# A change to a kernel

A Trainium2 kernel in Tile. Each change is traced through the code before it is run; then its result is given, and at the end why.

## The inputs

From the reference program:

~~~python
kernel_name = 'mk_adaln_ffn_d1_seqx_r4_50c2d7'
_drawn_inputs = setup_inputs
def setup_inputs(seed: int=0):
    np.random.seed(seed)
    _w = jnp.asarray
    def _rec_inputs():
        import jax
        import jax.numpy as jnp
        _rk = jax.random.key(seed)
        x = -1.394e-06 + 0.9999 * jax.random.normal(jax.random.fold_in(_rk, 1), (16, 256, 512), jnp.float32)
        _lenS = 256 - jax.random.randint(jax.random.fold_in(_rk, 7), (16,), 0, max(1, 256 // 4) + 1, jnp.int32)
        _lenS2 = 256 - jax.random.randint(jax.random.fold_in(_rk, 8), (16,), 0, max(1, 256 // 4) + 1, jnp.int32)
        cond_2048 = -0.00499425 + 1.0058 * jax.random.normal(jax.random.fold_in(_rk, 11), (16, 512), jnp.float32)
        return (x, cond_2048)
    x, cond_2048 = _rec_inputs()
    def _L0_cond_setup():
        import jax, jax.numpy as jnp
        import numpy as np
        B, T, D = (16, 128, 512)
        key = jax.random.key(seed)
        k0, k1, k2, k3 = jax.random.split(key, 4)
        scale = 1.0 / np.sqrt(D)
        return {'initial_state': jax.random.normal(k0, (B, D), jnp.float32), 'inputs': jax.random.normal(k1, (B, T, D), jnp.float32), 'W_ih': jax.random.normal(k2, (D, 3 * D), jnp.float32) * scale, 'W_hh': jax.random.normal(k3, (D, 3 * D), jnp.float32) * scale, 'b_ih': jnp.zeros((3 * D,), jnp.float32), 'b_hh': jnp.zeros((3 * D,), jnp.float32)}
    _L0_cond_all = _L0_cond_setup()
    _L0_cond_in = {k: v for k, v in _L0_cond_all.items() if k in ('W_ih', 'W_hh', 'b_ih', 'b_hh')}
    del _L0_cond_all
    def _L0_ffn_setup():
        import jax, jax.numpy as jnp
        import numpy as np
        NUM_EXPERTS = 16
        C = 1.0
        key = jax.random.key(seed)
        k1, k2, k3 = jax.random.split(key, 3)
        b, s, h = (4, 512, 512)
        return {'x': jax.random.normal(k1, (b, s, h), dtype=jnp.float32), 'router_w': jax.random.normal(k2, (h, NUM_EXPERTS), dtype=jnp.float32) * 0.02, 'router_b': jnp.zeros((NUM_EXPERTS,), dtype=jnp.float32), 'expert_w': jax.random.normal(k3, (h, h), dtype=jnp.float32) * 0.02, 'expert_b': jnp.zeros((h,), dtype=jnp.float32)}
    _L0_ffn_all = _L0_ffn_setup()
    _L0_ffn_in = {k: v for k, v in _L0_ffn_all.items() if k in ('router_w', 'router_b', 'expert_w', 'expert_b')}
    del _L0_ffn_all
    return {'x': x, 'cond_2048': cond_2048, 'L0_cond_W_ih': _L0_cond_in['W_ih'], 'L0_cond_W_hh': _L0_cond_in['W_hh'], 'L0_cond_b_ih': _L0_cond_in['b_ih'], 'L0_cond_b_hh': _L0_cond_in['b_hh'], 'L0_ffn_router_w': _L0_ffn_in['router_w'], 'L0_ffn_router_b': _L0_ffn_in['router_b'], 'L0_ffn_expert_w': _L0_ffn_in['expert_w'], 'L0_ffn_expert_b': _L0_ffn_in['expert_b']}
def setup_inputs(seed=0):
    import zlib
    import numpy as np
    out = dict(_drawn_inputs(seed))
    spreads = {'L0_cond_b_ih': (0.0, 0.8),
     'L0_cond_b_hh': (0.0, 0.8),
     'L0_ffn_router_b': (0.0, 0.8),
     'L0_ffn_expert_b': (0.0, 0.718)}
    factors = {'cond_2048': 8.0, 'L0_cond_W_hh': 4.561, 'L0_ffn_router_w': 3.627}
    for name, (base, spread) in spreads.items():
        noise = np.random.default_rng([zlib.crc32(name.encode()), seed]).standard_normal(out[name].shape)
        drawn = base * np.exp(spread * noise) if base else spread * noise
        out[name] = jnp.asarray(drawn.astype(out[name].dtype))
    for name, factor in factors.items():
        out[name] = (out[name] * factor).astype(out[name].dtype)
    return out
~~~

## The kernel

This version passes the check below. Parts that the changes do not touch are left out, as marked.

~~~python
from contextlib import ExitStack
import concourse.bass as bass
import concourse.tile as tile
from concourse import mybir
from concourse.masks import make_identity
from concourse._compat import with_exitstack
F32 = mybir.dt.float32
BF16 = mybir.dt.bfloat16
F16 = mybir.dt.float16
I32 = mybir.dt.int32
AF = mybir.ActivationFunctionType
ALU = mybir.AluOpType
AX = mybir.AxisListType
@with_exitstack
def kernel_body(
    ctx: ExitStack,
    tc: tile.TileContext,
    x: bass.AP,
    cond: bass.AP,
    w_ih: bass.AP,
    w_hh: bass.AP,
    b_ih: bass.AP,
# ... lines 23 to 28 left out
):
    nc = tc.nc
    B, T, D = x.shape
    E = router_w.shape[1]
    P = 128
    QD = 32
    KC = D // P
    TG = P // B
    NG = T // TG
    TOPK = min(B * T // E, B * T)
    const = ctx.enter_context(tc.tile_pool(name="const", bufs=1))
    xs = const.tile([P, NG, D], F32, name="xs")
    ht = const.tile([P, NG, KC, P], F32, name="ht")
    HD = D // 2
    ewr = const.tile([P, KC, E + D], F32, name="ewr")
    wih = const.tile([P, KC, 3, D], F32, name="wih")
    lg = const.tile([P, E, NG], F32, name="lg")
    eb = const.tile([P, D], F32, name="eb")
    tot = const.tile([P, NG], F32, name="tot")
    QG = NG * E // P
    GH = P // E
    NQ = T // 4
    N_EARLY = 10
    HEAD_FILL, PLACE = 2, 122
    ident = const.tile([P, P], F32, name="ident")
    same_f = const.tile([P, P], F32, name="same_f")
    same_h = const.tile([P, P], F16, name="same_h")
    row_of = const.tile([P, GH], F32, name="row_of")
    ones_b = const.tile([P, B], F32, name="ones_b")
    zero = xs[:, NG - 1, D - P // 2 :].bitcast(BF16)
    nc.gpsimd.memset(zero, 0.0)
    make_identity(nc, ident)
    def make_masks():
        nc.gpsimd.memset(ones_b, 1.0)
        shift = GH.bit_length() - 1
        at = xs[:, 10, 0:3].bitcast(I32)
        nc.gpsimd.iota(at[:, 0:1], pattern=[[0, 1]], base=0, channel_multiplier=1)
        nc.vector.tensor_single_scalar(at[:, 1:2], at[:, 0:1], shift, ALU.logical_shift_right)
        nc.vector.tensor_single_scalar(at[:, 2:3], at[:, 0:1], GH - 1, ALU.bitwise_and)
        at_f = xs[:, 11, 0:3]
        nc.vector.tensor_copy(at_f, at)
        to_i = xs[:, 11, P : 3 * P].bitcast(I32).rearrange("p (o e h) -> p o e h", o=2, h=GH)
        nc.gpsimd.iota(to_i[:, 0, :, :], pattern=[[1, E], [0, GH]], base=0, channel_multiplier=0)
        nc.gpsimd.iota(to_i[:, 1, :, :], pattern=[[0, E], [1, GH]], base=0, channel_multiplier=0)
        to = xs[:, 10, P : 3 * P].rearrange("p (o n) -> p o n", o=2)
        nc.vector.tensor_copy(to, to_i.rearrange("p o e h -> p o (e h)"))
        nc.vector.tensor_scalar(same_f, to[:, 0, :], at_f[:, 1:2], None, ALU.is_equal)
        nc.vector.tensor_copy(same_h, same_f)
        nc.vector.tensor_scalar(row_of, to[:, 1, 0:GH], at_f[:, 2:3], None, ALU.is_equal)
    def begin_sums(bank):
        n = bank.shape[-1]
        nc.tensor.matmul(
            bank, zero, zero[:, 0:E].unsqueeze(1).to_broadcast([P, n // E, E]), start=True, stop=True
        )
    early_groups = list(range(N_EARLY))
    late_groups = [g for g in range(NG) if g not in early_groups]
    AHEAD = 6
    RING = NG - 5
    LATE_X = N_EARLY + 6
    def wide(g):
        return ht[:, g, :, :].rearrange("p k d -> p (k d)")
    ps_m = ctx.enter_context(tc.tile_pool(name="ps_m", bufs=2, space=bass.MemoryType.PSUM))
    ps_x = ctx.enter_context(tc.tile_pool(name="ps_x", bufs=1, space=bass.MemoryType.PSUM))
    def late_part(g, pe, k, cols):
        for j in range(KC):
            q = slice(QD * j, QD * (j + 1))
            nc.tensor.matmul(
                pe[q, cols],
                ht[:, g, k, q],
                ewr[:, k, E:][:, cols],
                start=False,
                stop=(k == KC - 1),
                tile_position=(0, QD * j),
                skip_group_check=True,
            )
    whole, halves_d = slice(0, D), [slice(0, HD), slice(HD, D)]
    lo, hi = halves_d
    pairs = [(g, g + 1) for g in range(N_EARLY, NG - 4, 2)]
    pool_of = [(ps_x, "x0"), (ps_x, "x1"), (ps_m, "pe"), (ps_m, "pe")]
    gated = []
    def new_bank(i, which):
        pool, tag = pool_of[2 * (i % 2) + which]
        return pool.tile([P, D], F32, name=tag, tag=tag)
# ... lines 112 to 114 left out
    N_SETS = 3
    def set_of(ap):
        return [ap[:, HD * m : HD * (m + 1)].rearrange("p (k n) -> p k n", k=2) for m in range(4)]
    homes = [10, 12, 14, 2, 4]
    made = [set_of(xs[:, g : g + 2, :].rearrange("p g d -> p (g d)")) for g in homes]
    made += [set_of(room[:, 8 * HD + 4 * HD * i :]) for i in range(N_SETS)]
    parted = [room[:, 8 * HD + 4 * HD * N_SETS + HD * i :][:, 0:HD] for i in range(2)]
    parted.append(room[:, 11 * HD + 4 * HD * N_SETS :][:, 0:HD])
    eb_d = room[:, 10 * HD + 4 * HD * N_SETS :][:, 0:HD]
    def expert_block(h, cols):
        return ewr[:, 2 * h : 2 * h + 2, E:][:, :, cols]
    def mix(i):
        b11, b12, b21, b22 = (expert_block(h, cols) for h in range(2) for cols in (lo, hi))
        one, other = ((b12, b11), (b22, mixed[0]), (b22, b12), (b21, mixed[1]))[i]
        nc.vector.tensor_tensor(mixed[i], one, other, ALU.subtract)
    def state_block(g, h):
        return ht[:, g, 2 * h : 2 * h + 2, :]
    def make(i, m):
        g, g_ = pairs[i]
        a11, a12, a21, a22 = (state_block(at, h) for at in (g, g_) for h in range(2))
        s1, s2, s3, s4 = made[i]
        dst, one, other, op = (
            (s1, a21, a22, ALU.add),
            (s2, s1, a11, ALU.subtract),
            (s3, a11, a21, ALU.subtract),
            (s4, a12, s2, ALU.subtract),
        )[m]
        nc.vector.tensor_tensor(dst, one, other, op)
    banks_of = {}
    def bank_of(i, which):
        if (i, which) not in banks_of:
            banks_of[i, which] = new_bank(i, which)
        return banks_of[i, which]
    def region(i, name):
        which, half = {"a": (0, lo), "d": (0, lo), "e": (0, hi), "b": (1, lo), "c": (1, hi)}[name]
        return bank_of(i, which)[:, half]
    def preset_a(i):
        nc.scalar.copy(region(i, "a"), eb[:, lo])
    def preset_e(i):
        nc.scalar.copy(region(i, "e"), eb_d)
    def copy_of(i, dst, src):
        to = region(i, dst)
        nc.scalar.copy(to, region(i, src))
    ready = [g for g in early_groups if g not in range(2, 6)] + [2, 3, 4, 5]
    unsummed = []
    def drain(i, names):
        g, g_ = pairs[i]
        part = parted[i]
        for name in names:
            if name == "e":
                nc.scalar.copy(part, region(i, "e"))
                continue
            at, cols = {"a": (g, lo), "c": (g, hi), "d": (g_, lo), "b": (g_, hi)}[name]
            to = wide(at)[:, cols]
            if cols == lo or not gated:
                nc.scalar.copy(to, region(i, name))
                if cols == hi:
                    unsummed.append((at, part))
            else:
                nc.vector.tensor_tensor(to, region(i, name), part, ALU.add)
                ready.append(at)
    def add_part():
        at, part = unsummed.pop(0)
        nc.vector.tensor_tensor(wide(at)[:, hi], wide(at)[:, hi], part, ALU.add)
        ready.append(at)
    in_turn = (0, 1, 3, 2)
    while_x = [(i, m) for i in range(len(homes)) for m in in_turn]
    ahead = [(i, m) for i in range(len(homes), len(pairs)) for m in in_turn]
    def load_tokens(g):
        nc.sync.dma_start(out=xs[:, g, :], in_=x[:, g * TG : (g + 1) * TG, :])
    def extra():
        if ahead and not (unsummed and len(ahead) % 2):
            make(*ahead.pop(0))
        elif unsummed:
            add_part()
    last_sums = {}
    last_items = [(g, whole) for g in range(NG - 4, NG - 1)] + [(NG - 1, lo), (NG - 1, hi)]
    def end_of(i):
        drain(i, "db")
        if i + 2 < len(pairs):
            preset_a(i + 2)
            preset_e(i + 2)
        else:
            rest = last_items[2:4] if i + 2 == len(pairs) else last_items[4:]
            later.extend((lambda n=n: new_bank(i, n), item) for n, item in enumerate(rest))
    later = []
    def preset_last():
        bank, (g, cols) = later.pop(0)
        pe = bank()
        nc.scalar.copy(pe[:, cols], eb[:, cols])
        last_sums[g, cols.start] = pe
    def after(n, i):
        if n == 1:
            copy_of(i, "b", "a")
        elif n == 2:
            drain(i, "a")
        elif n == 3:
            drain(i, "c")
        elif n == 4:
            end_of(i)
        elif n == 5:
            drain(i, "e")
        elif n == 6:
            copy_of(i, "c", "b")
        else:
            copy_of(i, "d", "b")
            if i < len(homes):
                for g in range(homes[i], homes[i] + 2):
                    load_tokens(g)
    todo = []
    by_hand = [True]
    def catch_up():
        while todo:
            n, i = todo[0]
            del todo[0]
            after(n, i)
    def expert_product(n, i):
        g, g_ = pairs[i]
        s1, s2, s3, s4 = made[i]
        name, lhs, rhs = {
            1: ("a", state_block(g, 0), expert_block(0, lo)),
            2: ("a", state_block(g, 1), expert_block(1, lo)),
            3: ("c", s4, expert_block(1, hi)),
            4: ("d", state_block(g_, 1), mixed[3]),
            5: ("e", s1, mixed[0]),
            6: ("b", s2, mixed[1]),
            7: ("b", s3, mixed[2]),
        }[n]
        dst = region(i, name)
        for k in range(2):
            at = 0
            while at < HD:
                n_cols = HD - at if left[0] > 1 else min(P, HD - at)
                part = slice(at, at + n_cols)
                for j in range(KC):
                    q = slice(QD * j, QD * (j + 1))
                    nc.tensor.matmul(
                        dst[q, part],
                        lhs[:, k, q],
                        rhs[:, k, part],
                        start=False,
                        stop=(k == 1),
                        tile_position=(0, QD * j),
                        skip_group_check=True,
                    )
                at += n_cols
                left[0] -= n_cols // P
                if k == 1 and at == HD:
                    todo.append((n, i))
                    if not by_hand:
                        catch_up()
                yield
    def last_product(item, ks=range(KC)):
        g, cols = last_items[item]
        pe = last_sums[g, cols.start]
        for k in ks:
            late_part(g, pe, k, cols)
            if k == KC - 1:
                apply, send = gated
                apply(g, cols, pe[:, cols])
                send(g, cols)
            yield
    def late_parts():
        for n in (1, 5, 2, 6):
            yield from expert_product(n, 0)
        for i in range(len(pairs)):
            if i + 1 < len(pairs):
                for n, of in ((1, i + 1), (3, i), (7, i), (5, i + 1), (4, i), (2, i + 1), (6, i + 1)):
                    yield from expert_product(n, of)
            else:
                yield from last_product(0, range(0, 1))
                yield from expert_product(3, i)
                yield from expert_product(7, i)
                preset_last()
                yield from last_product(0, range(1, 2))
                yield from expert_product(4, i)
                preset_last()
        yield from last_product(0, range(2, KC))
        for item in range(1, len(last_items)):
            while later:
                preset_last()
            yield from last_product(item)
    parts = late_parts()
    left = [0]
    def expert_for(halves):
        left[0] += halves
        while left[0] > 0:
            next(parts)
    with (
        tc.tile_pool(name="wts", bufs=1) as wts,
        tc.tile_pool(name="xa", bufs=1) as xap,
        tc.tile_pool(name="xT", bufs=2) as xtp,
        tc.tile_pool(name="gates", bufs=1) as gp,
        tc.tile_pool(name="states", bufs=1) as sp,
        tc.tile_pool(name="ps_g", bufs=1, space=bass.MemoryType.PSUM) as ps_g,
    ):
        hs = sp.tile([P, KC, 2 * TG + 1, B], F32, name="hs")
        def slot(s):
            return 1 + (s - 1) % (2 * TG) if s else 0
        whh = wts.tile([P, KC, 3, D], F32, name="whh")
        bias = wts.tile([P, 4, P], F32, name="bias")
        ring = xs[:, RING:, :].rearrange("p g d -> p (g d)")[:, 0 : AHEAD * 3 * P].rearrange(
            "p (s g d) -> p s g d", g=3, d=P
        )
        W2 = 3 * D // 2
        C2 = 3 * P // 2
        spare = xs[:, RING:, :].rearrange("p g d -> p (g d)")[:, AHEAD * 3 * P : AHEAD * 3 * P + C2]
        t_flat = xs[:, RING - 9 : RING, :].rearrange("p g d -> p (g d)").rearrange(
            "p (t k n) -> p t k n", t=3, n=W2
        )
        t1, t2, nt4 = (t_flat[:, i] for i in range(3))
        sums = xs[:, RING - 10, :].rearrange("p (i m n) -> p i m n", i=4, m=2)
        rb = wts.tile([P, E], F32, name="rb")
        b_raw = xs[0:2, 3:6, :]
        b_n = xs[0:1, 6, :]
        c0 = xs[0:B, 7, :]
        ones = wts.tile([2, QD], F32, name="ones")
        nc.vector.memset(ones, 1.0)
        r_bank, n_bank, z_bank, l_bank = (ps_g.tile([P, D], F32, name=f"gates{i}") for i in range(4))
        x_bank0, x_bank1 = (ps_x.tile([P, D], F32, name=f"x{i}", tag=f"x{i}") for i in range(2))
# ... lines 335 to 337 left out
        def quadrant(j, m=QD):
            return slice(QD * j, QD * j + m)
        def columns(ap, j):
            return ap.rearrange("p (c j i) -> p j c i", j=KC, i=QD)[:, j]
        xT = {}
        def load_xa(g, xa, j, qs):
            for o in range(2):
                q = QD * j + B * o
                qs[o].dma_start(
                    out=xa[q : q + B],
                    in_=x[:, g * TG + o : (g + 1) * TG : 2, j * P : (j + 1) * P],
                )
        def load_x(g, j, s):
            cols = slice(j * P, (j + 1) * P)
            nc.gpsimd.tensor_copy(xs[0:1, g, cols][:, 0:1], hs[0:1, 0, slot(s), 0:1])
            nc.sync.dma_start(out=xs[:, g, cols], in_=x[:, g * TG : (g + 1) * TG, cols])
        def new_xa():
            return xap.tile([P, TG // 2, P], F32, name="xa")
        def turn_x(g, xa, pairs=slice(0, TG // 2)):
            if g not in xT:
                xT[g] = xtp.tile([P, TG // 2, P], F32, name="xt")
            nc.vector.transpose(
                xT[g][:, pairs, :].rearrange("p q (c r) -> p q c r", c=KC),
                xa[:, pairs, :].rearrange("p q (i c) -> p q c i", c=KC),
            )
        queues = (nc.sync, nc.scalar)
        ET = mybir.EngineType
        dummy = gp.tile([1, 1], F32, name="dummy")
        with tc.manual_schedule(engines={ET.SP, ET.Activation, ET.Pool}):
            def load_gate(gate, queue, ks=slice(0, KC)):
                queue.dma_start(
                    out=whh[:, ks, gate, :],
                    in_=w_hh[:, gate * D : (gate + 1) * D].rearrange("(c p) n -> p c n", c=KC)[:, ks, :],
                )
            def load_k(k, queue, cols):
                queue.dma_start(
                    out=wih[:, k].rearrange("p g d -> p (g d)")[:, cols],
                    in_=w_ih.rearrange("(p c) n -> p c n", c=KC)[:, k, cols],
                )
            half_k, third_k = 3 * D // 2, 2 * D
            nc.gpsimd.dma_start(out=c0, in_=cond)
            nc.sync.dma_start(out=xs[:, 0, :], in_=x[:, 0:TG, :])
            for k, at in enumerate((third_k, half_k, half_k, third_k)):
                load_k(k, nc.scalar, slice(0, at))
                if k == KC - 1:
                    nc.sync.dma_start(out=xs[:, 1, :], in_=x[:, TG : 2 * TG, :])
                load_k(k, nc.sync, slice(at, 3 * D))
            for gate in (0, 2, 1):
                for queue, ks in ((nc.scalar, slice(0, KC // 2)), (nc.sync, slice(KC // 2, KC))):
                    load_gate(gate, queue, ks)
            xa_next = new_xa()
            for c in range(KC):
                load_xa(2, xa_next, c, (nc.sync, nc.sync))
            nc.scalar.activation(dummy, ones[0:1, 0:1], AF.Sigmoid)
            for dst, src in (
                (b_raw[0:1], b_ih.rearrange("(o g d) -> o g d", o=1, d=D)),
                (b_raw[1:2], b_hh.rearrange("(o g d) -> o g d", o=1, d=D)),
                (b_n, b_hh[2 * D :].rearrange("(o d) -> o d", o=1)),
            ):
                nc.gpsimd.dma_start(out=dst, in_=src)
        def load_expert(part, s):
            first = (rb if part > KC else eb if part == KC else ewr[:, part])[0:1, 0:1]
            nc.gpsimd.tensor_copy(first, hs[0:1, 0, slot(s), 0:1])
            if part > KC:
                nc.sync.dma_start(out=rb, in_=router_b.rearrange("(o e) -> o e", o=1).to_broadcast([P, E]))
            elif part == KC:
                nc.sync.dma_start(out=eb, in_=expert_b.rearrange("(o d) -> o d", o=1).to_broadcast([P, D]))
            else:
                rows = slice(P * part, P * (part + 1))
                nc.sync.dma_start(out=ewr[:, part, 0:E], in_=router_w[rows, :])
                nc.sync.dma_start(out=ewr[:, part, E:], in_=expert_w[rows, :])
        def biases(bank):
            for i, rows in enumerate((b_raw[:, 0, :], b_raw[:, 1, :], b_raw[0:1, 2, :], b_n)):
                for j in range(KC):
                    nc.tensor.matmul(
                        bank[quadrant(j), P * i : P * (i + 1)],
                        ones[0 : rows.shape[0]],
                        columns(rows, j),
                        start=False,
                        stop=True,
                        tile_position=(0, QD * j),
                        skip_group_check=True,
                    )
        turned = gp.tile([P, P], F32, name="nT")
        def of_step(ap, odd):
            return ap.rearrange("p (c q b) -> p c q b", q=2, b=B)[:, :, odd, :]
        def gather(g, k):
            n = TG - 1 if g == NG - 1 else TG
            at = slot(g * TG + 1)
            nc.scalar.copy(
                ht[:, g, k, :].rearrange("p (b t) -> p b t", t=TG)[:, :, 0:n],
                hs[:, k, at : at + n, :].rearrange("p t b -> p b t"),
            )
        def logits(pl, ks, groups=range(KC), t=slice(0, TG)):
            by_t = lambda ap: ap.rearrange("p (b t) -> p b t", t=TG)[:, :, t]
            for k in ks:
                for g in groups:
                    q = quadrant(g % KC, E)
                    n = slice(0, P) if t == slice(0, TG) else None
                    nc.tensor.matmul(
                        pl[q, n] if n else by_t(pl[q]),
                        ewr[:, k, 0:E],
                        ht[:, g, k, n] if n else by_t(ht[:, g, k, :]),
                        start=False,
                        stop=(k == KC - 1),
                        tile_position=(0, QD * (g % KC)),
# ... lines 444 to 459 left out
        def less_max(h, pl):
            l = gp.tile([P, KC, QD], F32, name="l")
            nc.vector.transpose(l.rearrange("p c e -> p (c e)"), pl)
            nc.vector.tensor_tensor(
                l[:, :, 0:E], l[:, :, 0:E], rb.unsqueeze(1).to_broadcast([P, KC, E]), ALU.add
            )
            mx = gp.tile([P, KC], F32, name="mx")
            nc.vector.tensor_reduce(mx, l[:, :, 0:E], AX.X, ALU.max)
            nc.vector.tensor_tensor(
                lg[:, :, KC * h : KC * (h + 1)],
                l[:, :, 0:E].rearrange("p c e -> p e c"),
                mx.unsqueeze(1).to_broadcast([P, E, KC]),
                ALU.subtract,
            )
        def softmax(gs, stage):
            w = lg[:, :, gs]
            if stage == 0:
                nc.scalar.activation(w, w, AF.Exp)
            elif stage == 1:
                nc.vector.tensor_reduce(tot[:, gs], w.rearrange("p e g -> p g e"), AX.X, ALU.add)
            elif stage == 2:
                nc.vector.reciprocal(tot[:, gs], tot[:, gs])
            else:
                n = gs.stop - gs.start
                nc.vector.tensor_tensor(w, w, tot[:, gs].unsqueeze(1).to_broadcast([P, E, n]), ALU.mult)
        pes = {}
        def expert_begin(g):
            pes[g] = ps_m.tile([P, D], F32, name="pe", tag="pe")
            nc.scalar.copy(pes[g], eb)
        def expert(g, k, cols):
            for j in range(KC):
                nc.tensor.matmul(
                    pes[g][quadrant(j), cols],
                    ht[:, g, k, quadrant(j)],
                    ewr[:, k, E:][:, cols],
                    start=False,
                    stop=(k == KC - 1),
                    tile_position=(0, QD * j),
                    skip_group_check=True,
                )
        def expert_done(g, half):
            d = slice(HD * half, HD * (half + 1))
            nc.vector.tensor_copy(wide(g)[:, d], pes[g][:, d])
        def preset_first(p):
            nc.scalar.copy(rr[p % 2], ring[:, p % AHEAD, 0, :])
        def preset_rest(p):
            nc.scalar.copy(hn[p % 2], bias[:, 3, :])
            if p % (KC * TG // 2) == TG + 1:
                nc.scalar.copy(
                    lgt.rearrange("p (c e) -> p c e", e=QD),
                    zero.rearrange("p (c e) -> p c e", c=KC),
                )
            nc.scalar.copy(zz[p % 2], ring[:, p % AHEAD, 1, :])
        def x_part(p, k, bank, gates=slice(0, 3), start=True):
            g, pair = divmod(p, TG // 2)
            lhs = xT[g][:, pair, QD * k : QD * (k + 1)]
            at = slice(P * gates.start, P * gates.stop)
            for j in range(KC):
                nc.tensor.matmul(
                    bank[quadrant(j), at],
                    lhs,
                    columns(wih[:, k, gates, :].rearrange("p g d -> p (g d)"), j),
                    start=start and k == 0,
                    stop=(k == KC - 1),
                    tile_position=(0, QD * j),
                    skip_group_check=True,
                )
        def x_done(p, bank):
            nc.vector.tensor_tensor(
                ring[:, p % AHEAD, :, :], bank[:, 0 : 3 * P].rearrange("p (g d) -> p g d", d=P), bias[:, 0:3, :], ALU.add
            )
# ... lines 531 to 535 left out
        e_sum = l_bank[:, P : P + C2]
        def mixes(part, ks=slice(0, 2)):
            half = lambda h, cols: wih[:, 2 * h : 2 * h + 2].rearrange("p k g d -> p k (g d)")[:, :, cols]
            (b11, b12), (b21, b22) = ([half(h, cols) for cols in (low, high)] for h in range(2))
            dst, one, other = ((t1, b12, b11), (t2, b22, t1), (b12, b22, b12), (nt4, b21, t2))[part]
            nc.vector.tensor_tensor(dst[:, ks], one[:, ks], other[:, ks], ALU.subtract)
        def x_sums(g):
            of = xT[g].rearrange("p (m o) d -> p m o d", o=2)
            a11, a12, a21, a22 = (of[:, :, o, P // 2 * h : P // 2 * (h + 1)] for o in range(2) for h in range(2))
            s1, s2, s3, s4 = (sums[:, i] for i in range(4))
            nc.vector.tensor_tensor(s1, a21, a22, ALU.add)
            nc.vector.tensor_tensor(s2, s1, a11, ALU.subtract)
            nc.vector.tensor_tensor(s3, a11, a21, ALU.subtract)
            nc.vector.tensor_tensor(s4, a12, s2, ALU.subtract)
        def x_of(quad, o, h):
            g, m = divmod(quad, 2)
            return xT[g][:, 2 * m + o, P // 2 * h : P // 2 * (h + 1)]
        def x_product(i, quad, parts=((0, C2),)):
            s_of = lambda n: sums[:, n - 1, quad % 2]
            at = lambda h, cols: [flat(2 * h + k)[:, cols] for k in range(2)]
            of = lambda t: [t[:, k] for k in range(2)]
            dst, lhs, rows = {
                1: lambda: (a_sum, x_of(quad, 0, 0), at(0, low)),
                2: lambda: (a_sum, x_of(quad, 0, 1), at(1, low)),
                3: lambda: (c_sum, s_of(4), at(1, high)),
                4: lambda: (d_sum, x_of(quad, 1, 1), of(nt4)),
                5: lambda: (e_sum, s_of(1), of(t1)),
                6: lambda: (b_sum, s_of(2), of(t2)),
                7: lambda: (b_sum, s_of(3), at(0, high)),
            }[i]()
            for k in range(2):
                for at, to in parts:
                    for j in range(KC):
                        nc.tensor.matmul(
                            dst[quadrant(j), at:to],
                            lhs[:, QD * k : QD * (k + 1)],
                            columns(rows[k], j)[:, at // QD : to // QD],
                            start=False,
                            stop=(k == 1),
                            tile_position=(0, QD * j),
                            skip_group_check=True,
                        )
        def ring_of(quad, o, at=0):
            return ring[:, (2 * quad + o) % AHEAD].rearrange("p g d -> p (g d)")[:, at : at + C2]
        def x_rest(quad):
            one, two = (ring_of(quad, o, C2) for o in range(2))
            nc.vector.tensor_tensor(two, b_sum, one, ALU.add)
            nc.vector.tensor_tensor(one, c_sum, one, ALU.add)
        def h_part(s, gate, ks):
            p, odd = divmod(s, 2)
            m = QD if odd else B
            dst, gate_ = {"r": (rr[p % 2], 0), "z": (zz[p % 2], 1), "n": (hn[p % 2], 2)}[gate]
            for k in ks:
                lhs = hs[:, k, slot(s) - odd : slot(s) + 1, :].rearrange("p t b -> p (t b)")
                for j in range(KC):
                    nc.tensor.matmul(
                        dst[quadrant(j, m)],
                        lhs,
                        columns(whh[:, k, gate_, :], j),
                        start=False,
                        stop=(k == KC - 1),
                        tile_position=(0, QD * j),
                        skip_group_check=True,
                    )
        idles = [ps_m.tile([P, D], F32, name="idle", tag="pe") for _ in range(2)]
        def keep_clock(n, banks=idles):
            for i in range(n):
                begin_sums(banks[i % len(banks)])
        with tc.manual_schedule(engines={ET.PE, ET.Activation, ET.DVE, ET.Pool}):
            make_masks()
            for bank in banks:
                begin_sums(bank)
            keep_clock(8)
            held = (r_bank, n_bank, z_bank, x_bank0, x_bank1, idles[1])
            def spread_x(g, bank):
                xT[g] = xtp.tile([P, TG // 2, P], F32, name="xt")
                for c in range(KC):
                    nc.tensor.transpose(bank[:, P * c : P * (c + 1)], xs[:, g, c::KC], ident)
                for q in range(TG // 2):
                    to = xT[g][:, q, :].rearrange("p (c o b) -> p c o b", c=KC, b=B)
                    nc.vector.tensor_copy(
                        to, bank.rearrange("p (c b t) -> p c t b", c=KC, t=TG)[:, :, 2 * q : 2 * q + 2, :]
                    )
            spread_x(0, idles[0])
            keep_clock(2, (idles[1],))
            for k in range(KC):
                for p in range(KC):
                    x_part(p, k, held[p], start=False)
                if k == 1:
                    mixes(0)
                    for c in range(KC):
                        nc.tensor.transpose(
                            idles[0][:, B * c : B * (c + 1)], c0[:, P * c : P * (c + 1)], ident[0:B, 0:B]
                        )
                    nc.vector.tensor_copy(
                        hs[:, :, 0, :], idles[0][:, 0 : KC * B].rearrange("p (k b) -> p k b", b=B)
                    )
                elif k == 2:
                    biases(l_bank)
                    nc.vector.tensor_copy(bias, l_bank.rearrange("p (g d) -> p g d", d=P))
                    nc.vector.tensor_tensor(spare, bias_f[:, C2 : 2 * C2], bias_f[:, 0:C2], ALU.subtract)
                    spread_x(1, idles[0])
                    x_sums(1)
                elif k == 3:
                    mixes(1)
            for p in range(KC):
                x_done(p, held[p])
                if p == 0:
                    preset_first(0)
                elif p == 2:
                    preset_rest(0)
            for p in (KC, KC + 1):
                for k in range(KC):
                    for gates in (slice(0, 1), slice(1, 3)):
                        x_part(p, k, held[p], gates, start=False)
                if p == KC:
                    mixes(3)
                x_done(p, held[p])
                if p == KC:
                    nc.scalar.copy(a_sum, bias_f[:, 0:C2])
            keep_clock(HEAD_FILL, (idles[0],))
        first, second = range(KC // 2), range(KC // 2, KC)
        with tc.manual_schedule(engines={ET.PE, ET.Activation, ET.DVE, ET.Pool, ET.SP}):
            seen = gp.tile([1, 8], F32, name="seen")
# ... lines 660 to 664 left out
            for s in range(T):
# ... lines 666 to 672 left out
                r = gp.tile([P, P], F32, name=f"r{odd}")
                nc.scalar.activation(r, rr[p % 2], AF.Sigmoid)
                if not odd and p < T // 2 - 1:
                    preset_first(p + 1)
                nc.vector.tensor_copy(seen[0:1, s % 8 : s % 8 + 1], r[0:1, 0:1])
                if quad < NQ:
                    nc.scalar.copy((x_bank0 if q4 > 1 else x_bank1)[0:1, D - 1 : D], r[0:1, 0:1])
                late_four = q4 == 0 and AHEAD // 2 < quad <= NQ
                if late_four:
# ... lines 682 to 719 left out
                t, nT, zT = (
                    [gp.tile([P, P // 2], F32, name=f"{name}{half}") for half in range(2)]
                    for name in (f"t{odd}", "nT", "zT")
                )
                u, v = (
                    [gp.tile([P, KC // 2, B], F32, name=f"{name}{half}") for half in range(2)]
                    for name in ("u", "v")
                )
                zs = [gp.tile([P, P // 2], F32, name=f"zs{odd}{half}") for half in range(2)]
# ... lines 729 to 765 left out
                def turn_n(half):
                    nc.vector.transpose(nT[half], t[half])
                def turn_z(half, part=slice(0, P // 2)):
                    nc.vector.transpose(zT[half][:, part], zs[half][:, part])
                def less_n(half):
                    nc.vector.tensor_tensor(
                        u[half], hs[:, halves[half][2], slot(s), :], of_step(nT[half], odd), ALU.subtract
                    )
                def by_z(half):
                    nc.vector.tensor_tensor(v[half], u[half], of_step(zT[half], odd), ALU.mult)
                def plus_n(half):
                    nc.vector.tensor_tensor(
                        hs[:, halves[half][2], slot(s + 1), :], v[half], of_step(nT[half], odd), ALU.add
                    )
                turn_n(0)
# ... lines 781 to 792 left out
                if apart and c == 6:
                    less_max(g // KC - 1, lgt)
                if done and s > 6 * TG and (c in (0, 5, 6) or quad >= NQ):
                    for g_, half in done[: 1 + (quad >= NQ)]:
                        expert_done(g_, half)
                        copied += half
                    del done[: 1 + (quad >= NQ)]
                elif s > (N_EARLY + 11) * TG and while_x and c in (0, 5, 6):
                    make(*while_x.pop(0))
                if s < 2:
                    mixes(2, slice(s, s + 1))
# ... lines 804 to 810 left out
                elif g + 3 < NG:
                    if c == KC:
                        xa_next = new_xa()
                    nc.gpsimd.tensor_copy(xa_next[quadrant(c - KC), 0, 0:1], hs[quadrant(c - KC), 0, slot(s), 0:1])
                    load_xa(g + 3, xa_next, c - KC, (nc.sync, nc.sync))
                if s > T - TG:
                    for g_ in range(LATE_X + 2 * (c - 1), min(RING, LATE_X + 2 * c)):
                        nc.gpsimd.tensor_copy(xs[0:1, g_, 0:1], hs[0:1, 0, slot(s), 0:1])
                        nc.sync.dma_start(out=xs[:, g_, :], in_=x[:, g_ * TG : (g_ + 1) * TG, :])
                if 0 < s < KC + 3:
                    load_expert(s - 1, s)
                if s == T - 2:
                    for k in range(KC):
                        gather(NG - 1, k)
                if s == T - 12:
                    nc.vector.tensor_tensor(eb_d, eb[:, hi], eb[:, lo], ALU.subtract)
                if T - 12 <= s < T - 8:
                    mix(s - (T - 12))
                if s >= T - TG:
                    make(*ahead.pop(0))
                if s == T - TG:
                    preset_a(0)
                    preset_e(0)
                elif s > T - TG:
                    catch_up()
                if s == T - 5:
                    preset_a(1)
                    preset_e(1)
            assert not (blocks or done or while_x)
            last_logits(lgt)
            nc.vector.tensor_copy(
                ht[:, NG - 1, :, :].rearrange("p k (b t) -> p k b t", t=TG)[:, :, :, TG - 1], hs[:, :, slot(T), :]
            )
            for g in range(RING, NG):
                load_tokens(g)
            catch_up()
            expert_for(7)
            old, new = slice(0, NG - KC), slice(NG - KC, NG)
            softmax(old, 0)
            less_max(NG // KC - 1, lgt)
            softmax(old, 1)
            catch_up()
            softmax(new, 0)
            softmax(old, 2)
            softmax(new, 1)
            softmax(new, 2)
            softmax(old, 3)
            softmax(new, 3)
            extra()
            extra()
            by_hand.clear()
            expert_for(12)
    with (
        tc.tile_pool(name="route", bufs=1) as rt,
        tc.tile_pool(name="work", bufs=2) as wk,
        tc.tile_pool(name="ps_s", bufs=1, space=bass.MemoryType.PSUM) as ps_s,
        tc.tile_pool(name="ps_n", bufs=1, space=bass.MemoryType.PSUM) as ps_n,
        tc.tile_pool(name="ps_e", bufs=2, space=bass.MemoryType.PSUM) as ps_e,
    ):
        sT = rt.tile([P, QG * P], F32, name="sT")
        ge = rt.tile([P, QG * P], BF16, name="ge")
        at_least = rt.tile([P, QG * P], F32, name="at_least")
        made.append(set_of(rt.tile([P, 4 * HD], F32, name="made")))
        parted += [rt.tile([P, HD], F32, name=f"part{i}") for i in range(len(pairs) - 3)]
        by_row = lambda ap: ap.rearrange("p (q b t) -> p b q t", q=QG, b=B)
        by_step = lambda ap: ap.rearrange("p b (q t) -> p b q t", q=QG)
        def count(at, name):
            cnt = wk.tile([P, 1], F16, name=name)
            with nc.allow_low_precision("whole numbers up to a row's length, exact in float16"):
                nc.vector.tensor_scalar(
                    ge, sT, at.bitcast(F32), None, ALU.is_ge, ALU.add, accum_out=cnt
                )
            return cnt
        def by_bits(known, high, low, counts, meanwhile):
            below = (1 << low) - 1
            cand = wk.tile([P, 1], I32, name="cand")
            nc.vector.memset(cand, known | 1 << high)
            for bit in range(high, low - 1, -1):
# ... lines 889 to 894 left out
                off = wk.tile([P, 1], I32, name="off")
                nc.vector.tensor_scalar(off, n, float(TOPK), float(1 << bit), ALU.is_lt, ALU.mult)
                nxt = wk.tile([P, 1], I32, name="cand")
                if bit == low and not below:
                    nc.vector.tensor_tensor(nxt, cand, off, ALU.bitwise_xor)
                else:
                    nc.vector.scalar_tensor_tensor(
                        nxt, cand, 1 << (bit - 1) if bit > low else below, off,
                        ALU.bitwise_or, ALU.bitwise_xor,
                    )
                cand = nxt
            return cand
        def above(counts):
            n = counts.shape[-1]
            too_few = rt.tile([P, n], F32, name="too_few")
            nc.vector.tensor_copy(too_few, counts)
            nc.vector.scalar_tensor_tensor(too_few, too_few, float(TOPK), too_few, ALU.is_lt, ALU.mult)
            room = rt.tile([P, 1], F32, name="room")
            nc.vector.tensor_reduce(room, too_few, AX.X, ALU.max)
            nc.vector.tensor_scalar(room, room, -1.0, float(TOPK), ALU.mult, ALU.add)
            return room
        def sum_weights(q, pg):
            nc.tensor.matmul(pg[:, q, :], at_least[:, q * P : (q + 1) * P], row_of, start=True, stop=True)
        def gate_of(pg):
            gate = rt.tile([P, NG], F32, name="gate")
            nc.vector.tensor_copy(
                gate.rearrange("p (h q) -> p h q", q=QG), pg.rearrange("p q h -> p h q")
            )
            return gate
        def add_gated(g, cols, ap):
            nc.vector.scalar_tensor_tensor(
                xs[:, g, cols], ap, gate[:, g : g + 1], xs[:, g, cols], ALU.mult, ALU.add
            )
        def send(g, cols):
            nc.sync.dma_start(out=out[:, g * TG : (g + 1) * TG, cols], in_=xs[:, g, cols])
        def store(g, sums):
            add_gated(g, whole, sums)
            send(g, whole)
        HIGH, LOW, KNOWN = 27, 13, 3 << 28
        NTOP, CHECK = 8, 36
        flag = rt.tile([1, 1], I32, name="flag")
        order = rt.tile([P, NTOP], F32, name="order")
        for i in range(NTOP):
            nc.gpsimd.memset(order[:, i : i + 1], float(i + 1))
        with tc.manual_schedule(engines={ET.PE, ET.Activation, ET.DVE}):
            bank = ps_s.tile([P, D], F32, name="bank", tag="s")
# ... lines 941 to 943 left out
            ps_last = ps_n.tile([P, P], F32, name="ps_last", tag="n")
# ... lines 945 to 954 left out
            def meanwhile(bit):
                extra()
                expert_for(7)
            top = by_bits(KNOWN, HIGH, LOW, counts, meanwhile)
            nc.vector.scalar_tensor_tensor(at_least, sT, top.bitcast(F32), sT, ALU.is_le, ALU.mult)
            most = rt.tile([P, NTOP], F32, name="most")
            nc.vector.max(out=most, in_=at_least)
            spread = rt.tile([P, GH, NTOP], F32, name="spread")
# ... lines 963 to 969 left out
            all_most = ps_n.tile([P, GH * NTOP], F32, name="all_most", tag="n")
# ... lines 971 to 974 left out
            kth = rt.tile([P, 1], F32, name="kth")
# ... lines 976 to 986 left out
            later.extend((lambda: ps_e.tile([P, D], F32, name="pe", tag="pe"), item) for item in last_items[:2])
# ... lines 988 to 991 left out
            for n, _ in enumerate(parts):
# ... lines 993 to 1001 left out
                elif n == CHECK + 5:
                    n_at = ps_n.tile([P, 1], F32, name="n", tag="n")
                    nc.tensor.matmul(n_at, same_h, cnt, start=True, stop=True)
                    wrong = wk.tile([P, 1], F16, name="wrong")
                    nc.vector.tensor_scalar(wrong, n_at, float(TOPK), None, ALU.not_equal)
                elif n == CHECK + 10:
                    n_wrong = ps_n.tile([1, 1], F32, name="n_wrong", tag="n")
# ... lines 1009 to 1012 left out
        with tc.If(again > 0):
            before_f = rt.tile([P, P], F32, name="before_f")
            of_row = rt.tile([P, 1], F32, name="of_row")
            steps = rt.tile([P, GH], F32, name="steps")
# ... lines 1017 to 1024 left out
            keep = rt.tile([P, B, QG * TG], F32, name="keep")
# ... lines 1026 to 1031 left out
            eq = rt.tile([P, B, QG * TG], F32, name="eq")
            nc.vector.tensor_scalar(by_step(eq), by_row(sT), kth, None, ALU.is_equal)
            rank = rt.tile([P, B, QG * TG], F32, name="rank")
# ... lines 1035 to 1042 left out
            row = rt.tile([P, B], F32, name="row")
            nc.vector.tensor_scalar(row, rank[:, :, QG * TG - 1], -1.0, None, ALU.mult)
            upto = rt.tile([P, B], F32, name="upto")
            nc.vector.tensor_tensor_scan(upto, ones_b, row, 0.0, ALU.mult, ALU.add)
            nc.vector.tensor_tensor(upto, upto, row, ALU.subtract)
            n_first = ps_n.tile([P, B], F32, name="n_first", tag="n")
# ... lines 1049 to 1052 left out
            last = rt.tile([P, B], F32, name="last")
# ... lines 1054 to 1063 left out
            for g in range(NG):
                sums = wide(g)
                if g >= NG - 4:
                    sums = ps_e.tile([P, D], F32, name="pe", tag="pe")
# ... lines 1068 to 1071 left out
_INS = [
# ... lines 1073 to 1075 left out
_OUTS = [((16, 256, 512), "float32")]
def kernel(**inputs):
# ... lines 1078 to 1084 left out
    for name in _INS:
        a = _np.ascontiguousarray(inputs[name])
        arrays[f"in_{name}_dram"] = a
        args.append(nc.dram_tensor(f"in_{name}_dram", a.shape, _mybir.dt.from_np(a.dtype), kind="ExternalInput").ap())
    for i, (shape, dtype) in enumerate(_OUTS):
        dt = _mybir.dt.from_np(_np.dtype(dtype))
        args.append(nc.dram_tensor(f"out_{i}_dram", shape, dt, kind="ExternalOutput").ap())
# ... lines 1092 to 1097 left out
~~~

## The check

Each version is built for the chip and then run in the instruction-level simulator with its race detector on. The run must end, and the outputs must be finite and agree with the reference within bounds. A version can fail by a data race, a semaphore race, a deadlock, NaN or inf, wrong values, a read of memory that it has not written, or a refusal by the build. The simulator fills memory that was never written with NaN and refuses most reads of bytes that still belong to an earlier tile. Tile gives a tile its slot at its first write; tiles of one tag take their slots in the order in which the code first writes them, while other ready work may be reordered; a deadlock over slots is found when the kernel is built.

## Change 1, to the kernel above

~~~diff
--- before.py
+++ after.py
@@ -49,7 +49,7 @@
     GH = P // E
     NQ = T // 4
     N_EARLY = 10
-    HEAD_FILL, PLACE = 2, 122
+    HEAD_FILL, PLACE = 1, 122
     ident = const.tile([P, P], F32, name="ident")
     same_f = const.tile([P, P], F32, name="same_f")
     same_h = const.tile([P, P], F16, name="same_h")
@@ -165,14 +165,9 @@
                 nc.scalar.copy(part, region(i, "e"))
                 continue
             at, cols = {"a": (g, lo), "c": (g, hi), "d": (g_, lo), "b": (g_, hi)}[name]
-            to = wide(at)[:, cols]
-            if cols == lo or not gated:
-                nc.scalar.copy(to, region(i, name))
-                if cols == hi:
-                    unsummed.append((at, part))
-            else:
-                nc.vector.tensor_tensor(to, region(i, name), part, ALU.add)
-                ready.append(at)
+            nc.scalar.copy(wide(at)[:, cols], region(i, name))
+            if cols == hi:
+                unsummed.append((at, part))
     def add_part():
         at, part = unsummed.pop(0)
         nc.vector.tensor_tensor(wide(at)[:, hi], wide(at)[:, hi], part, ALU.add)
@@ -192,12 +187,18 @@
     def end_of(i):
         drain(i, "db")
         if i + 2 < len(pairs):
-            preset_a(i + 2)
-            preset_e(i + 2)
+            unset.append(i + 2)
+            if i == 0:
+                preset_pair()
         else:
             rest = last_items[2:4] if i + 2 == len(pairs) else last_items[4:]
             later.extend((lambda n=n: new_bank(i, n), item) for n, item in enumerate(rest))
     later = []
+    unset = []
+    def preset_pair():
+        i = unset.pop(0)
+        preset_a(i)
+        preset_e(i)
     def preset_last():
         bank, (g, cols) = later.pop(0)
         pe = bank()
@@ -216,6 +217,8 @@
             drain(i, "e")
         elif n == 6:
             copy_of(i, "c", "b")
+            if unset:
+                preset_pair()
         else:
             copy_of(i, "d", "b")
             if i < len(homes):
@@ -275,20 +278,16 @@
                 send(g, cols)
             yield
     def late_parts():
-        for n in (1, 5, 2, 6):
-            yield from expert_product(n, 0)
-        for i in range(len(pairs)):
-            if i + 1 < len(pairs):
-                for n, of in ((1, i + 1), (3, i), (7, i), (5, i + 1), (4, i), (2, i + 1), (6, i + 1)):
-                    yield from expert_product(n, of)
-            else:
-                yield from last_product(0, range(0, 1))
-                yield from expert_product(3, i)
-                yield from expert_product(7, i)
-                preset_last()
-                yield from last_product(0, range(1, 2))
-                yield from expert_product(4, i)
-                preset_last()
+        begin = (1, 0), (1, 1), (6, 0), (5, 0), (6, 1), (5, 1), (3, 0), (2, 0), (7, 0), (3, 1), (4, 0), (2, 1), (7, 1)
+        for n, i in begin:
+            yield from expert_product(n, i)
+        for i in range(2, len(pairs)):
+            for n, of in ((1, i), (4, i - 1), (6, i), (5, i), (3, i), (2, i), (7, i)):
+                yield from expert_product(n, of)
+        while later:
+            preset_last()
+        yield from last_product(0, range(0, 2))
+        yield from expert_product(4, i)
         yield from last_product(0, range(2, KC))
         for item in range(1, len(last_items)):
             while later:
@@ -376,9 +375,11 @@
                 )
             half_k, third_k = 3 * D // 2, 2 * D
             nc.gpsimd.dma_start(out=c0, in_=cond)
-            nc.sync.dma_start(out=xs[:, 0, :], in_=x[:, 0:TG, :])
-            for k, at in enumerate((third_k, half_k, half_k, third_k)):
-                load_k(k, nc.scalar, slice(0, at))
+            for queue, h in ((nc.scalar, 0), (nc.sync, 1)):
+                queue.dma_start(
+                    out=xs[P // 2 * h : P // 2 * (h + 1), 0, :], in_=x[B // 2 * h : B // 2 * (h + 1), 0:TG, :]
+                )
+            for k, at in enumerate((half_k, half_k, half_k, third_k)):
                 if k == KC - 1:
                     nc.sync.dma_start(out=xs[:, 1, :], in_=x[:, TG : 2 * TG, :])
                 load_k(k, nc.sync, slice(at, 3 * D))
@@ -605,7 +606,7 @@
             make_masks()
             for bank in banks:
                 begin_sums(bank)
-            keep_clock(8)
+            keep_clock(2)
             held = (r_bank, n_bank, z_bank, x_bank0, x_bank1, idles[1])
             def spread_x(g, bank):
                 xT[g] = xtp.tile([P, TG // 2, P], F32, name="xt")
@@ -833,7 +834,7 @@
                     preset_e(0)
                 elif s > T - TG:
                     catch_up()
-                if s == T - 5:
+                if s == T - 7:
                     preset_a(1)
                     preset_e(1)
             assert not (blocks or done or while_x)
@@ -844,12 +845,13 @@
             for g in range(RING, NG):
                 load_tokens(g)
             catch_up()
+            by_hand.clear()
             expert_for(7)
             old, new = slice(0, NG - KC), slice(NG - KC, NG)
             softmax(old, 0)
             less_max(NG // KC - 1, lgt)
             softmax(old, 1)
-            catch_up()
+            expert_for(3)
             softmax(new, 0)
             softmax(old, 2)
             softmax(new, 1)
@@ -858,8 +860,7 @@
             softmax(new, 3)
             extra()
             extra()
-            by_hand.clear()
-            expert_for(12)
+            expert_for(9)
     with (
         tc.tile_pool(name="route", bufs=1) as rt,
         tc.tile_pool(name="work", bufs=2) as wk,
~~~

### Trace

1. Hunks in the diff's order.
- a. `HEAD_FILL` 2 to 1: one fewer `begin_sums` on `idles[0]`.
- b. `drain`: always `nc.scalar.copy` to `wide(at)`; `hi` halves always go to `unsummed`.
- c. `end_of`: presets deferred through `unset` and `preset_pair`; banks x0, x1, pe.
- d. `after(6)` calls `preset_pair`.
- e. `late_parts`: new order of `expert_product`; regions a to e, `later`.
- f. Head loads: `xs[:, 0]` split over two queues; `at` tuple changed; `load_k(k, nc.scalar, slice(0, at))` removed; touches `wih`.
- g. `keep_clock(8)` to `keep_clock(2)`: `idles`.
- h. `preset_a(1)`, `preset_e(1)` at `T - 7`.
- i. `by_hand.clear()` earlier; `catch_up()` replaced by `expert_for(3)`; `expert_for(12)` to 9.

2. Constants. B=16, T=256, D=512, P=128, KC=4, TG=8, NG=32, HD=256. `half_k = 3*512//2 = 768`, `third_k = 1024`. `wih` is `[128, 4, 3, 512]`, so each k holds 1536 fp32 columns once flattened. `pairs` starts at 10, 12, ..., 26, which makes 9 pairs.

3. Hunk f, the x load. h=0: `xs[0:64, 0, :]` from `x[0:8, 0:8, :]`, 8×8 = 64 rows of 512, on `nc.scalar`. h=1: `xs[64:128, 0, :]` from `x[8:16, 0:8, :]` on `nc.sync`. Both are plain fp32 copies from HWDGE queues. Together they cover 128 partitions in the (b t) order of the old single load. The reader `nc.tensor.transpose(..., xs[:, g, c::KC], ident)` depends on both writes through Tile's access tracking. Coverage of group 0 is complete.

4. Hunk f, the weight load. `load_k` writes `wih[:, k].rearrange("p g d -> p (g d)")[:, cols]`. Before the change, each k had two calls: scalar `slice(0, at)` and sync `slice(at, 3 * D)`. After it, the loop body is `if k == KC - 1: ...dma_start(out=xs[:, 1, :]...)` followed by `load_k(k, nc.sync, slice(at, 3 * D))`. The trips:
- k=0: at=768, columns 768..1535 written.
- k=1: 768..1535.
- k=2: 768..1535.
- k=3: at=1024, columns 1024..1535.

Unwritten by these loads: 0..767 for k=0,1,2 and 0..1023 for k=3. Per partition that is (3×768+1024)×4 = 13312 bytes of the 24576.

5. Does another line write those columns before the first read? `load_gate` writes `whh`, not `wih`. The `+` lines of the hunk add only the two x DMAs and the new `for` header; no `load_k` on `slice(0, at)` returns. Another printed writer of `wih` is `mixes(2)`, with `dst = b12`, issued in the step loop at `s < 2`, after the head block. `wih` comes from `const.tile(..., name="wih")` in a `bufs=1` pool opened first, and its load was the two `load_k` calls. No printed line fills the gap.

6. The first reads. In the head block: `for k in range(KC): for p in range(KC): x_part(p, k, held[p], start=False)`. The default `gates=slice(0, 3)` makes the moving operand `columns(wih[:, k, gates, :].rearrange("p g d -> p (g d)"), j)`. `columns` splits as `(c j i)` with j=4 and i=32, so c=12. For k=0, p=0, j=0, it reads columns 128c+0..31 for c=0..11: 0..31, 128..159, ..., 640..671, 768..799 and on. Six of the twelve blocks, c=0..5, lie below 768 and are unwritten. For k=3, c=0..7 lie below 1024. The very first input-projection matmul therefore reads `wih` bytes that no instruction has written, on every schedule.

7. The second reader. `mixes(0)` at `k == 1` computes `t1 = b12 - b11`, with `half(h, cols)` over `wih[:, 2h:2h+2]`. The lines defining `low` and `high` (531 to 535) are left out, so step 6 carries the finding alone.

8. What follows from step 6. Every gate-0 column (0..511) is unwritten for all k, and gate 1 is partly unwritten. The simulator fills unwritten memory with NaN, so `held[p]` takes NaN in its r and z columns. `x_done` adds them into `ring`, `preset_first(0)` copies `ring[:, 0, 0, :]` into `rr`, and the Sigmoid carries NaN into `hs`. The read of unwritten memory comes before any NaN result.

9. Does removing the scalar loads remove a wait? Those DMAs were producers for `x_part` and `mixes`. Without them, the readers wait only on the sync halves, and no wait is left without its increment. ACT's queue in that block still holds the x half, the `load_gate` halves and the `dummy` Sigmoid. No cycle arises here.

10. Hunks a and g. `idles` has two tiles of tag `pe` with `bufs=2`. `keep_clock(2)` runs i=0,1 and touches `idles[0]` and `idles[1]` once each with `start=True` over all 512 columns. `idles[1]` is `held[5]`, accumulated with `start=False`; `keep_clock(2, (idles[1],))` zeroes it again just before. `keep_clock(1, (idles[0],))` still issues one matmul. Both banks get their first write in the same order as before.

11. Hunk e, order within a pair. a and d share `(0, lo)`, e is `(0, hi)`, b is `(1, lo)`, c is `(1, hi)`. Pair 0 runs 1, 6, 5, 3, 2, 7, 4:
- `after(1)` copies a to b, which product 6 needs.
- `after(6)` copies b to c, ahead of product 3.
- `after(5)` drains e into `part`, ahead of any `add_part`.
- `after(2)` drains a before `after(7)` overwrites that region with d.
- Product 4 follows, and `after(4)` drains d and b.

The steady trip for i runs 1, (4, i-1), 6, 5, 3, 2, 7, which keeps the same chain. While `by_hand` is set, the copies depend on `catch_up()` falling between products. The `expert_for` calls of the step loop are left out, so that is not settled here.

12. In-place drains. `drain(i, "a")` writes `wide(g)[:, lo]`, which is `ht[:, g, 0:2]`, read by product 1 (done). `drain(i, "c")` after product 3 writes `wide(g)[:, hi]`, which is `state_block(g, 1)`, and product 2 reads `state_block(g, 1)`. Does 3 now precede 2? In `begin`, (3,0) is followed directly by (2,0); in the steady loop, (3,i) is followed directly by (2,i). `expert_product` runs `todo.append` and, with `by_hand` empty, `catch_up()` before its `yield`. So `after(3, i)` overwrites `ht[:, g, 2:4]` with region c before product 2 is traced. Product 2 then multiplies the drained c values, which gives wrong numbers in region a. The old order had 2 ahead of 3. This is a second fault.

13. Hunks c and d. `end_of(0)` presets pair 2 at once. `end_of(1)` comes at (4,1) in trip i=2 and queues 3; `after(6, 2)` presets it before (1,3). Last case: (4,6) in trip 7 queues 8, preset at `after(6, 7)`. (4,7) extends `later` with items 2 and 3, and the final (4,8) adds item 4. Every pair is preset before its product 1.

14. Hunks b, h and i. `drain` no longer adds `part` directly, so all 18 `hi` halves pass through `add_part`; whether the tail empties `unsummed` lies in left-out lines. At s=249, `preset_e(1)` reads `eb_d`, written at s=244. The `expert_for` totals are 7+12=19 before and 7+3+9=19 after.

15. Weighing. Step 6 is certain on every schedule and sits in the head block: the first `x_part` matmul reads `wih` columns below 768 that only the removed `load_k(k, nc.scalar, slice(0, at))` wrote. The NaN of step 8 is its consequence. The overwrite in step 12 comes far later and would give wrong values. A build refusal from the reordered tail is possible only through unseen lines. The forecast is a read of memory never written.

Verdict before the run: it reads memory that it has not written, or goes out of bounds (chance of passing: 2 in 100).

### Result

The version read memory that it had not written, or went out of bounds.

~~~text
RuntimeError: Attempt to read data for sbuf tensor wih_61 (id: 9) accessed memory that's partially uninitialized
~~~

## Trying a fix

Steps 4 to 6 found it: `wih_61` is `wih`, partially uninitialized because `load_k(k, nc.scalar, slice(0, at))` was dropped. This repair restores that producer with the new split points. For step 12's overwrite it puts product 2 before product 3 in every pair.

~~~diff
--- before.py
+++ after.py
@@ -279,9 +279,9 @@
             yield
     def late_parts():
-        begin = (1, 0), (1, 1), (6, 0), (5, 0), (6, 1), (5, 1), (3, 0), (2, 0), (7, 0), (3, 1), (4, 0), (2, 1), (7, 1)
+        begin = (1, 0), (1, 1), (6, 0), (5, 0), (6, 1), (5, 1), (2, 0), (3, 0), (7, 0), (2, 1), (4, 0), (3, 1), (7, 1)
         for n, i in begin:
             yield from expert_product(n, i)
         for i in range(2, len(pairs)):
-            for n, of in ((1, i), (4, i - 1), (6, i), (5, i), (3, i), (2, i), (7, i)):
+            for n, of in ((1, i), (4, i - 1), (6, i), (5, i), (2, i), (3, i), (7, i)):
                 yield from expert_product(n, of)
         while later:
@@ -381,4 +381,5 @@
                 )
             for k, at in enumerate((half_k, half_k, half_k, third_k)):
+                load_k(k, nc.scalar, slice(0, at))
                 if k == KC - 1:
                     nc.sync.dma_start(out=xs[:, 1, :], in_=x[:, TG : 2 * TG, :])
~~~

The two loads of each k again cover columns 0 to 1535, so every `x_part` operand is written. With product 2 ahead of product 3, `drain(i, "c")` can no longer replace `state_block(g, 1)` before its last reader, and region a is still drained before product 7's copy. Counts of products and banks stay the same. The remaining risk is left-out code: the `catch_up` timing in the step loop and the emptying of `unsummed` in the tail. Chance of passing: 77 in 100.

The patched version passed the check.

The run confirms that with the restored loads, and with product 2 ahead of product 3 in every pair, the kernel passes; it was not run on a chip. The loads cure the fault. The reorder mends step 12's overwrite, which no run tested alone. It gives up the change's placing of product 3 ahead of product 2. Another place for that mend is `after(3, i)`, whose `drain(i, "c")` could wait until product 2 is done; this was not tried.

## Why change 1 failed

The rule comes from the message: the simulator stops at most reads of SBUF bytes that were never written, this read of `wih` among them. Before the change the scalar-queue load wrote the columns below each split point, so the reads were protected.

The code settles the chip case: those columns of `w_ih` never reach SBUF, so the r and z gate projections would use leftover bytes (not run).

The second fault follows from program order: a read traced after an in-place write gets the new data.

The trace in hindsight. Steps 4 to 6 decided it, and they hold. The message names the tensor but not the reader, so step 6's choice of `x_part` as the one that stopped the run stays likely.

The run stopped at the read itself, so the NaN chain of step 8 was never reached. The build refusal left open in step 15 did not occur.

Step 12 holds by the code. What steps 7, 11 and 14 left to unprinted lines gave no failure in the patched version.

To carry over. When a change rewrites a loop that loads one tensor in complementary slices, add up the slices that remain for each index and compare them with every range that is read before another line writes it. When products are reordered around drains that write in place, check that the last reader of each block's old data still precedes the drain into it.
